# A change to a kernel

A Trainium2 kernel in Tile for eight cores. Each change is traced through the code before it is run; then its result is given, and at the end why.

## The inputs

From the reference program:

~~~python
kernel_name = 'mk_hybrid_d1_jaxref_r8_c690c8'
~~~

The reference program's inputs, by name, type and shape, before any split over the cores:

~~~text
L0_attn_a_x: bfloat16 [1, 1024, 256]
L0_attn_a_Wqkv: bfloat16 [256, 768]
L0_attn_a_Wo: bfloat16 [256, 256]
L0_attn_b_W_c: bfloat16 [256, 64]
L0_attn_b_W_cp: bfloat16 [256, 192]
L0_attn_b_W_qc: bfloat16 [192, 2048]
L0_attn_b_W_qr: bfloat16 [192, 1024]
L0_attn_b_W_kc: bfloat16 [64, 2048]
L0_attn_b_W_kr: bfloat16 [256, 64]
L0_attn_b_W_v: bfloat16 [64, 2048]
L0_attn_b_W_o: bfloat16 [2048, 256]
L0_attn_b_W_idx: bfloat16 [256, 1024]
L0_attn_b_W_gate: bfloat16 [256, 8]
L0_attn_b_W_sq: bfloat16 [128, 128]
L0_attn_b_W_sk: bfloat16 [128, 128]
L0_attn_b_W_sv: bfloat16 [128, 128]
L0_attn_b_W_iout: bfloat16 [128, 256]
L0_ffn_w_fc: bfloat16 [1024, 256]
L0_ffn_w_proj: bfloat16 [256, 1024]
~~~

## The kernel

This version passes the check below.

~~~python
import math
import numpy as np
from concourse import bass, mybir
from concourse.kernels.custom_comms.mesh import tile_mesh_einops_device
A = mybir.AluOpType
F = mybir.ActivationFunctionType
X = mybir.AxisListType.X
bf = mybir.dt.bfloat16
f32 = mybir.dt.float32
CORES = ("core_a", "core_b", "hbm")
GROUPS = [list(range(8))]
NEG = -1.0e30
QB, QEPS = 128.0, 1e-6
def input_shard_spec():
    c = CORES
    return {
        "L0_attn_a_x": (None, c, None),
        "L0_attn_b_W_qc": (None, c),
        "L0_attn_b_W_qr": (None, c),
        "L0_attn_b_W_kc": (None, c),
        "L0_attn_b_W_v": (None, c),
        "L0_attn_b_W_o": (c, None),
        "L0_attn_b_W_idx": (None, c),
        "L0_ffn_w_fc": (c, None),
        "L0_ffn_w_proj": (None, c),
    }
def _rope_tables():
    inv = 1.0 / 10000.0 ** (np.arange(0, 64, 2)[:32].astype(np.float32) / 64)
    fr = np.outer(np.arange(1024, dtype=np.float32), inv)
    cos, sin = np.cos(fr).T, np.sin(fr).T
    c2 = np.concatenate([cos, cos], 0)
    s2 = np.concatenate([-sin, sin], 0)
    t = np.concatenate([c2, s2], 1)
    return np.concatenate([t, t], 0).astype(np.float32)
ET = mybir.EngineType
def kernel(tc, ins, outs):
    nc = tc.nc
    out = outs[0]
    from contextlib import ExitStack
    with ExitStack() as ctx:
        cp = ctx.enter_context(tc.sbuf_pool(name="const", bufs=1))
        wp = ctx.enter_context(tc.sbuf_pool(name="work", bufs=3))
        pp = ctx.enter_context(tc.sbuf_pool(name="probs", bufs=4))
        ps_s = ctx.enter_context(tc.psum_pool(name="ps_s", bufs=2))
        ps_t = ctx.enter_context(tc.psum_pool(name="ps_t", bufs=3))
        ps_o = ctx.enter_context(tc.psum_pool(name="ps_o", bufs=1))
        sched = ExitStack()
        ctx.push(sched)
        sched.enter_context(tc.manual_schedule(engines={ET.PE, ET.Activation, ET.DVE, ET.SP, ET.Pool}))
        P = lambda n: ins["L0_attn_b_" + n][:, :]
        def sb(name, shape, dt=bf):
            return cp.tile(shape, dt, name=name)
        def wt(name, shape, dt=bf, tag=None):
            return wp.tile(shape, dt, name=name, tag=tag or name)
        def mbank(name, shape, dt=f32):
            return ps_t.tile(shape, dt, name=name, tag="t")
        def vcopy(o, i):
            nc.vector.tensor_copy(out=o, in_=i)
        def acopy(o, i, scale=1.0):
            nc.scalar.activation(out=o, in_=i, func=F.Copy, scale=scale)
        def mm(o, l, r, start, stop):
            nc.tensor.matmul(o, lhsT=l, rhs=r, start=start, stop=stop)
        x0 = sb("x0", [128, 256])
        nc.sync.dma_start(out=x0[:], in_=ins["L0_attn_a_x"][0])
        eye_d = nc.inline_tensor(np.eye(128, dtype=np.float32), name="eye128")
        idf = sb("idf", [128, 128], f32)
        nc.scalar.dma_start(out=idf[:], in_=eye_d[:])
        pid = nc.sync.partition_id()
        wq = sb("wq", [128, 2, 3, 32])
        wqkv = ins["L0_attn_a_Wqkv"]
        for j in range(3):
            nc.sync.dma_start(
                out=wq[:, :, j, :],
                in_=wqkv[:, bass.ds(pid * 32 + 256 * j, 32)].rearrange("(k p) c -> p k c", p=128))
        wff = sb("wff", [128, 2, 256])
        nc.scalar.dma_start(out=wff[:, 0, :], in_=ins["L0_ffn_w_fc"][:, :])
        nc.scalar.dma_start(out=wff[:, 1, :].rearrange("p (t o) -> p t o", t=2),
                            in_=ins["L0_ffn_w_proj"].rearrange("(t p) o -> p t o", p=128))
        def load(name, shape, src):
            t = sb(name, shape)
            nc.sync.dma_start(out=t[:], in_=src)
            return t
        wqr0 = load("wqr0", [128, 128], P("W_qr")[0:128, :])
        wqr1 = load("wqr1", [64, 128], P("W_qr")[128:192, :])
        wkr = load("wkr", [128, 2, 64], P("W_kr").rearrange("(k p) c -> p k c", p=128))
        wc = load("wc", [128, 2, 64], P("W_c").rearrange("(k p) c -> p k c", p=128))
        wqc0 = load("wqc0", [128, 256], P("W_qc")[0:128, :])
        wqc1 = load("wqc1", [64, 256], P("W_qc")[128:192, :])
        wkc = load("wkc", [64, 256], P("W_kc"))
        wv = load("wv", [64, 256], P("W_v"))
        wcp = load("wcp", [128, 2, 192], P("W_cp").rearrange("(k p) c -> p k c", p=128))
        woa = load("woa", [128, 2, 256], ins["L0_attn_a_Wo"].rearrange("(k p) c -> p k c", p=128))
        wo = load("wo", [128, 2, 256], P("W_o").rearrange("(h p) c -> p h c", p=128))
        wg = load("wg", [128, 2, 8], P("W_gate").rearrange("(k p) c -> p k c", p=128))
        rope_d = nc.inline_tensor(_rope_tables(), name="ropetab")
        rope_v = rope_d.rearrange("p (a t) -> p a t", a=2)
        rto = sb("rto", [128, 2, 128], f32)
        nc.sync.dma_start(out=rto[:], in_=rope_v[:, :, bass.ds(pid * 128, 128)])
        rt = sb("rt", [128, 2, 1024], f32)
        nc.sync.dma_start(out=rt[:], in_=rope_v)
        widx = load("widx", [128, 2, 128], P("W_idx").rearrange("(k p) c -> p k c", p=128))
        wsm = sb("wsm", [128, 4, 128])
        for j, n in enumerate(["W_sq", "W_sk", "W_sv"]):
            nc.sync.dma_start(out=wsm[:, j, :], in_=P(n))
        nc.sync.dma_start(out=wsm[:, 3, :], in_=P("W_iout")[:, 0:128])
        own_d = nc.inline_tensor(np.tile(np.arange(64, dtype=np.float32), (8, 1)), name="ownid")
        own8 = sb("own8", [8, 8], f32)
        nc.sync.dma_start(out=own8[:], in_=own_d[:, bass.ds(pid * 8, 8)])
        tok_d = nc.inline_tensor(np.arange(1, 129, dtype=np.float32).reshape(128, 1), name="tokid")
        tok = sb("tok", [128, 1], f32)
        nc.sync.dma_start(out=tok[:], in_=tok_d[:])
        zero = sb("zero", [128, 512])
        nc.vector.memset(zero[:], 0.0)
        onesf = sb("onesf", [128, 128], f32)
        nc.vector.memset(onesf[:], 1.0)
        mhalf = sb("mhalf", [128, 1], f32)
        nc.vector.memset(mhalf[:], -0.5)
        sgn = sb("sgn", [128, 4], f32)
        nc.vector.memset(sgn[:, 0:2], 1.0)
        nc.vector.memset(sgn[:, 2:4], -1.0)
        onesb = sb("onesb", [128, 128])
        nc.vector.memset(onesb[:], 1.0)
        wqp = sb("wqp", [128, 2, 2, 4, 32])
        nc.vector.memset(wqp[:], 0.0)
        va = sb("va", [128, 8, 2, 17])
        nc.vector.memset(va[:], 1.0)
        kpack = sb("kpack", [128, 322])
        nc.vector.memset(kpack[:, 320:322], 1.0)
        mrow = sb("mrow", [128, 1024])
        nc.gpsimd.memset(mrow[:], 0.0)
        nc.gpsimd.affine_select(out=mrow[:, 896:1024], in_=mrow[:, 896:1024], pattern=[[-1, 128]],
                                compare_op=A.is_ge, fill=NEG, base=0, channel_multiplier=1)
        qz = [sb("qz0", [128, 1024]), sb("qz1", [128, 1024])]
        for t in qz:
            nc.gpsimd.memset(t[:], 0.0)
        kTa = sb("kTa", [128, 1024])
        nc.vector.memset(kTa[64:128, :], 0.0)
        nc.vector.memset(kTa[64:65, :], 1.0)
        idb = sb("idb", [128, 128])
        vcopy(idb[:], idf[:])
        def sbank(name, shape, dt=f32):
            return ps_s.tile(shape, dt, name=name, tag="s")
        def tbank(name, shape, dt=f32):
            return ps_t.tile(shape, dt, name=name, tag="t")
        def warm(n, bank=tbank, cols=512):
            t = bank("warm", [128, cols])
            for _ in range(n):
                mm(t[:], zero[:, 0:128], zero[:, 0:cols], True, True)
        warm(9)
        def meanvar(x_ap, nm):
            st = wt(nm + "s", [128, 6], f32, "bns")
            nc.vector.bn_stats(out=st[:], in_=x_ap)
            mv = wt(nm + "mv", [128, 2], f32, "mv")
            nc.vector.bn_aggr(out=mv[:], in_=st[:])
            return mv
        def rsqrt(v_ap, eps, nm, c=1.0):
            t = wt(nm + "e", [128, 1], f32, "rse")
            nc.vector.tensor_scalar(out=t[:], in0=v_ap, scalar1=c, scalar2=eps, op0=A.mult, op1=A.add)
            r = wt(nm + "r", [128, 1], f32, "rsr")
            nc.gpsimd.tensor_tensor(out=r[:], in0=t[:], in1=mhalf[:], op=A.pow)
            return r
        def transposes(pt, src, n):
            for j in range(n):
                nc.tensor.transpose(pt[:, j, :], in_=src(j), identity=idb[:])
        def gather(dst, src, pat, stream=None):
            tile_mesh_einops_device(tc, dst, src, repeat=pat, replica_groups=GROUPS, stream=stream)
        mv = meanvar(x0[:], "ln0")
        r0 = rsqrt(mv[:, 1:2], 1e-5, "ln0")
        xn = sb("xn", [128, 256])
        nc.vector.tensor_scalar(out=xn[:], in0=x0[:], scalar1=mv[:, 0:1], scalar2=r0[:], op0=A.subtract, op1=A.mult)
        pt = mbank("ptx", [128, 2, 128], bf)
        transposes(pt, lambda j: xn[:, j * 128:(j + 1) * 128], 2)
        xT = sb("xT", [128, 2, 128])
        vcopy(xT[:], pt[:])
        warm(6)
        xTall = sb("xTall", [128, 8, 2, 128])
        gather(xTall[:], xT[:], "R p k t -> S p R k t")
        gsum = sb("gsum", [128, 2], f32)
        for j in range(2):
            junk = wt("gj", [128, 256])
            nc.scalar.activation(out=junk[:], in_=wff[:, j, :], func=F.Abs, accum_out=gsum[:, j:j + 1])
        gsall = sb("gsall", [128, 8, 2], f32)
        gather(gsall[:], gsum[:], "R p k -> S p R k", "b")
        for j in range(2):
            nc.vector.tensor_scalar_mul(
                out=wqp[:, :, j, 0:2, 0:16],
                in0=wq[:, :, j, :].rearrange("p k (h c) -> p k h c", h=2), scalar1=0.25 if j == 0 else 1.0)
        gam = sb("gam", [128, 3, 2], f32)
        gfc, gpj = gam[:, 0, 0:1], gam[:, 0, 1:2]
        tlo = sb("tlo", [128, 2, 256]); thi = sb("thi", [128, 2, 256])
        wpk = sb("wpk", [128, 512])
        wall = sb("wall", [128, 8, 512])
        fills = []
        held = []
        def filler(pe=None, post=None):
            fills.append((pe, post))
        def step():
            while held:
                held.pop()()
            if fills:
                pe, post = fills.pop(0)
                if pe:
                    pe()
                if post:
                    held.append(post)
        hold = {}
        def g_pe():
            gst = wt("gst", [128, 2], f32)
            nc.vector.reduce_sum(out=gst[:], in_=gsall[:].rearrange("p r k -> p k r"), axis=X)
            hold["g"] = mbank("pg", [128, 2])
            mm(hold["g"][:], onesf[:], gst[:], True, True)
        def g_post():
            acopy(gam[:, 0, :], hold["g"][:], 1.0 / 262144)
            nc.gpsimd.tensor_scalar(out=gam[:, 1, :], in0=gam[:, 0, :], scalar1=1e-6, scalar2=0.5, op0=A.add, op1=A.mult)
            nc.gpsimd.tensor_scalar(out=gam[:, 2, :], in0=gam[:, 0, :], scalar1=1e-6, scalar2=-0.5, op0=A.add, op1=A.mult)
            for j in range(2):
                nc.gpsimd.tensor_scalar(out=thi[:, j, :], in0=wff[:, j, :], scalar1=gam[:, 1, j:j + 1], scalar2=None, op0=A.is_gt)
                nc.gpsimd.tensor_scalar(out=tlo[:, j, :], in0=wff[:, j, :], scalar1=gam[:, 2, j:j + 1], scalar2=None, op0=A.is_lt)
            nc.gpsimd.tensor_tensor(out=thi[:], in0=thi[:], in1=tlo[:], op=A.subtract)
        def t_pe():
            hold["t"] = mbank("ptw", [128, 4, 128], bf)
            transposes(hold["t"], lambda j: thi[:, j // 2, (j % 2) * 128:(j % 2) * 128 + 128], 4)
        def t_post():
            vcopy(wpk[:], hold["t"][:].rearrange("p a b -> p (a b)"))
            gather(wall[:], wpk[:], "R p c -> S p R c", "b")
        sc = 1.0 / math.sqrt(192.0)
        wqT = sb("wqT", [128, 2, 320])
        R0 = sb("R0", [128, 384]); R1 = sb("R1", [64, 384])
        wcpT0 = sb("wcpT0", [128, 2, 128]); wcpT1 = sb("wcpT1", [64, 2, 128])
        wqa = sb("wqa", [128, 2, 384])
        wka = sb("wka", [128, 2, 4, 64])
        wcd = sb("wcd", [128, 2, 2, 64])
        wvo = sb("wvo", [128, 256])
        wvoall = sb("wvoall", [128, 8, 256])
        def ropecols(a, b, src, nh):
            s = src.rearrange("p (h d two) -> p h two d", h=nh, two=2)
            nc.gpsimd.tensor_copy(out=a.rearrange("p (h two d) -> p h two d", h=nh, two=2), in_=s)
            b = b.rearrange("p (h two d) -> p h two d", h=nh, two=2)
            nc.gpsimd.tensor_copy(out=b[:, :, 0, :], in_=s[:, :, 1, :])
            nc.gpsimd.tensor_copy(out=b[:, :, 1, :], in_=s[:, :, 0, :])
        def f_pool():
            ropecols(R0[:, 128:256], R0[:, 256:384], wqr0[:], 2)
            ropecols(R1[:, 128:256], R1[:, 256:384], wqr1[:], 2)
            for k in range(2):
                ropecols(wka[:, k, 0, :], wka[:, k, 2, :], wkr[:, k, :], 1)
            nc.gpsimd.tensor_copy(out=wka[:, :, 1, :], in_=wka[:, :, 0, :])
            nc.gpsimd.tensor_copy(out=wka[:, :, 3, :], in_=wka[:, :, 2, :])
            for d in range(2):
                nc.gpsimd.tensor_copy(out=wcd[:, :, d, :], in_=wc[:])
            nc.gpsimd.tensor_tensor(out=wof[:], in0=wo[:, 0, :], in1=wo[:, 1, :], op=A.add)
        def f_wqT():
            pt = hold["wqT"] = tbank("pwt", [128, 2, 320], bf)
            for h in range(2):
                hs = slice(h * 128, h * 128 + 128)
                nc.tensor.transpose(pt[:, h, 0:128], in_=wqc0[:, hs], identity=idb[:])
                nc.tensor.transpose(pt[:, h, 128:192], in_=wqc1[:, hs], identity=idb[0:64, 0:64])
                nc.tensor.transpose(pt[:, h, 192:256], in_=wkc[:, hs], identity=idb[0:64, 0:64])
                nc.tensor.transpose(pt[:, h, 256:320], in_=wv[:, hs], identity=idb[0:64, 0:64])
        def f_R():
            pr = hold["R"] = tbank("pr", [128, 256])
            for h in range(2):
                o = (1 - h) * 64
                mm(pr[:, o:o + 64], wqT[:, h, 0:128], wqT[:, h, 192:256], True, True)
                mm(pr[0:64, 128 + o:192 + o], wqT[:, h, 128:192], wqT[:, h, 192:256], True, True)
        def f_R_post():
            acopy(R0[:, 0:128], hold["R"][:, 0:128])
            acopy(R1[:, 0:128], hold["R"][0:64, 128:256])
        def f_cpT():
            pt = hold["cp"] = tbank("pcp", [128, 2, 2, 128], bf)
            for k in range(2):
                nc.tensor.transpose(pt[:, 0, k, :], in_=wcp[:, k, 0:128], identity=idb[:])
                nc.tensor.transpose(pt[0:64, 1, k, :], in_=wcp[:, k, 128:192], identity=idb[:])
        def f_cpT_post():
            acopy(wcpT0[:], hold["cp"][:, 0])
            acopy(wcpT1[:], hold["cp"][0:64, 1])
        def f_wqa(k):
            pr = hold["qa"] = mbank("pr2", [128, 384])
            mm(pr[:], wcpT0[:, k, :], R0[:], True, False)
            mm(pr[:], wcpT1[:, k, :], R1[:], False, True)
        def f_wvo():
            pr = hold["vo"] = mbank("pr3", [128, 256])
            for h in range(2):
                mm(pr[h * 64:h * 64 + 64, :], wqT[:, h, 256:320], wo[:, h, :], True, True)
        wsT = sb("wsT", [128, 3, 128])
        BT = sb("BT", [128, 128], f32)
        GT = sb("GT", [128, 128], f32)
        GW = sb("GW", [128, 256])
        wof = sb("wof", [128, 256], f32)
        widxT = sb("widxT", [128, 2, 128], f32)
        WB = sb("WB", [128, 2, 128])
        def f_sp0():
            hold["s0"] = tbank("psw", [128, 5, 128], bf)
            transposes(hold["s0"], lambda j: wsm[:, j, :] if j < 3 else widx[:, j - 3, :], 5)
        def f_sp0_post():
            acopy(wsT[:], hold["s0"][:, 0:3, :])
            acopy(widxT[:], hold["s0"][:, 3:5, :])
        def f_wb():
            hold["wb"] = tbank("pwb", [128, 2, 128])
            for k in range(2):
                mm(hold["wb"][:, k, :], widxT[:, k, :], BT[:], True, True)
        def f_sp1():
            pr = hold["s1"] = mbank("psb", [128, 256])
            mm(pr[:, 0:128], wsT[:, 1, :], wsT[:, 0, :], True, True)
            mm(pr[:, 128:256], wsm[:, 3, :], wsT[:, 2, :], True, True)
        def f_sp1_post():
            acopy(BT[:], hold["s1"][:, 0:128], 1.0 / math.sqrt(128.0))
            acopy(GT[:], hold["s1"][:, 128:256], 0.125)
        def f_sp2():
            hold["s2"] = mbank("psg", [128, 256])
            mm(hold["s2"][:], GT[:], wof[:], True, True)
        def attention(order, qn, kn, kblk, dv, vaug, orow, post, mode, augq=None):
            units = [(t, h) for t in order for h in range(2)]
            n = len(units)
            S, SM, NM, PR, PT, PS = {}, {}, {}, {}, {}, {}
            ND = {}
            po = {}
            later = []
            def e_s(i):
                t, h = units[i]
                S[i] = ps_s.tile([128, 1024], f32, name="s", tag="s")
                nk = (t + 1) * 128
                for c in range(0, nk, 512):
                    w = min(512, nk - c)
                    mm(S[i][:, c:c + w], qn(t, h), kn(h, c // 512, w), True, True)
            def e_max(i):
                t, h = units[i]
                nk = (t + 1) * 128
                if mode(t, h) == "T":
                    SM[i] = wt("smb", [128, 1024], bf)
                    NM[i] = wt("nmb", [128, 1], bf)
                else:
                    SM[i] = wt("sm", [128, 1024], f32)
                    NM[i] = wt("nm", [128, 1], f32)
                nc.vector.tensor_tensor_reduce(out=SM[i][:, 0:nk], in0=S.pop(i)[:, 0:nk], in1=mrow[:, 1024 - nk:],
                                               scale=-1.0, scalar=-NEG, op0=A.add, op1=A.min, accum_out=NM[i][:])
                if augq is None and i >= 4 and mode(t, h) == "T":
                    ND[i] = wt("ndb", [128, 128], bf)
                    nc.gpsimd.tensor_tensor(out=ND[i][:], in0=mrow[:, 896:1024], in1=NM[i][:].to_broadcast([128, 128]),
                                            op=A.add)
            def e_aug(i):
                t, h = units[i]
                if augq is None or t < 4:
                    return
                pa = mbank("pa", [1, 128])
                mm(pa[:], NM[i][:], idb[:], True, True)
                acopy(augq(t, h), pa[:])
            def e_st(i, b):
                t, h = units[i]
                if mode(t, h) != "T" or b > t:
                    return
                w = min(4, t + 1 - b)
                p = ps_t.tile([128, 4, 128], f32, name="st", tag="t")
                aug = augq is not None and t >= 4
                nd = i in ND and b + w == t + 1
                m = 0 if aug else w - nd
                if m:
                    nc.tensor.matmul(p[:, 0:m, :], lhsT=NM[i][:].to_broadcast([128, 128]),
                                     rhs=idb[:].unsqueeze(1).to_broadcast([128, m, 128]), start=True, stop=False,
                                     skip_group_check=True)
                for kb in range(b, b + w):
                    nc.tensor.matmul(p[:, kb - b, :], lhsT=kblk(kb, h), rhs=qn(t, h), start=m == 0 and kb == b,
                                     stop=(kb == b + w - 1 and kb != t), skip_group_check=True)
                if b + w == t + 1:
                    nc.tensor.matmul(p[:, t - b, :], lhsT=ND[i][:] if nd else mrow[:, 896:1024], rhs=idb[:], start=False,
                                     stop=True, skip_group_check=True)
                PT.setdefault(i, []).append(p)
            def e_exp(i):
                t, h = units[i]
                if mode(t, h) == "T":
                    return
                nk = (t + 1) * 128
                PR[i] = wt("pr_", [128, 1024])
                nc.scalar.activation(out=PR[i][:, 0:nk], in_=SM.pop(i)[:, 0:nk], func=F.Exp, bias=NM.pop(i)[:], scale=-1.0)
            def e_t(i):
                t, h = units[i]
                if mode(t, h) == "T":
                    PS[i] = pp.tile([128, 8, 128], bf, name="pT", tag="pT")
                    for b, p in zip(range(0, t + 1, 4), PT.pop(i)):
                        w = min(4, t + 1 - b)
                        nc.scalar.activation(out=PS[i][:, b:b + w, :], in_=p[:, 0:w, :], func=F.Exp)
                    return
                PT[i] = ps_t.tile([128, 8, 128], bf, name="pt", tag="t")
                p = PR.pop(i)
                transposes(PT[i], lambda j: p[:, j * 128:(j + 1) * 128], t + 1)
            def e_ev(i):
                t, h = units[i]
                if mode(t, h) == "T":
                    return
                PS[i] = pp.tile([128, 8, 128], bf, name="pT", tag="pT")
                (acopy if mode(t, h) == "A" else vcopy)(PS[i][:, 0:t + 1, :], PT.pop(i)[:, 0:t + 1, :])
            def e_pv(i):
                t, h = units[i]
                if h == 0:
                    po[t] = (ps_s if t == order[-1] else ps_o).tile([128, 2, dv + 1], f32, name="po",
                                                                    tag="s" if t == order[-1] else "o")
                p = PS.pop(i)
                for kb in range(t + 1):
                    mm(po[t][:, h, :], p[:, kb, :], vaug(kb, h), kb == 0, kb == t)
            def e_norm(i):
                t, h = units[i]
                if h == 0:
                    return
                rc = wt("rc", [128, 2, 1], f32)
                nc.vector.reciprocal(out=rc[:], in_=po[t][:, :, dv:dv + 1])
                nc.vector.tensor_tensor(out=orow(t), in0=po.pop(t)[:, :, 0:dv], in1=rc[:].to_broadcast([128, 2, dv]),
                                        op=A.mult)
                later.append(t)
            stages = [(e_s, 0), (e_t, 3), (e_ev, 4), (lambda i: e_st(i, 0), 2), (e_exp, 2), (lambda i: e_st(i, 4), 2),
                      (e_norm, 6), (e_pv, 5), (e_max, 1)]
            if augq is not None:
                stages = [(e_s, 0), (e_t, 4), (e_aug, 2), (lambda i: e_st(i, 0), 3), (lambda i: e_st(i, 4), 3),
                          (e_pv, 6), (e_max, 1), (e_norm, 7)]
            st = lambda i: (e_st(i, 0), e_st(i, 4))
            for i in range(n + 1):
                while augq is not None and held:
                    held.pop()()
                for f, lag in stages:
                    if 0 <= i - lag < n:
                        f(i - lag)
                while later:
                    post(later.pop(0))
                step()
            if augq is None:
                e_t(n - 2)
            else:
                st(n - 2)
                e_t(n - 3)
                e_pv(n - 5)
            st(n - 1)
            if augq is not None:
                e_t(n - 2)
            e_norm(n - 5)
            e_pv(n - 4)
            step()
            e_t(n - 1)
            e_pv(n - 3)
            e_norm(n - 3)
            post(later.pop(0))
            e_pv(n - 2)
            e_pv(n - 1)
            step()
            e_norm(n - 1)
            warm(1, sbank)
            post(later.pop(0))
            warm(1, sbank)
            post(later.pop(0))
        def proj(half):
            cs = slice(half * 512, half * 512 + 512)
            p = {}
            for j in (1, 0):
                p[j] = (ps_t if half else ps_s).tile([128, 512], f32, name="pq", tag="t" if half else "s")
                for k in range(2):
                    mm(p[j][:], wqp[:, k, j].rearrange("p a b -> p (a b)"), xTall[:, half * 4:half * 4 + 4, k, :], k == 0, k == 1)
            (acopy if half else vcopy)(kTa[0:64, cs], p[1][0:64, :])
            acopy(qz[0][0:32, cs], p[0][0:32, :])
            (acopy if half else vcopy)(qz[1][32:64, cs], p[0][32:64, :])
        pvh = {}
        def v_half(b):
            def pe():
                pv = pvh[b] = mbank("pv", [128, 4, 32])
                for t in range(4):
                    for k in range(2):
                        mm(pv[:, t, :], xTall[:, b + t, k, :], wq[:, k, 2, :], k == 0, k == 1)
            def post():
                acopy(va[:, b:b + 4, :, 0:16], pvh[b][:].rearrange("p t (h c) -> p t h c", h=2))
            filler(pe, post)
        oa = sb("oa", [128, 8, 32])
        proj(0)
        proj(1)
        filler()
        filler()
        v_half(0)
        v_half(4)
        filler(g_pe, g_post)
        filler(None, f_pool)
        for _ in range(7):
            filler()
        filler(t_pe, t_post)
        ORDER = [1, 3, 5, 7, 6, 4, 2, 0]
        attention(ORDER,
                  lambda t, h: qz[h][:, t * 128:t * 128 + 128],
                  lambda h, c, w: kTa[:, c * 512:c * 512 + w],
                  lambda kb, h: kTa[:, kb * 128:kb * 128 + 128],
                  16, lambda kb, h: va[:, kb, h, :],
                  lambda t: oa[:, t, :].rearrange("p (h c) -> p h c", h=2), lambda t: None,
                  lambda t, h: "T", lambda t, h: qz[h][64:65, t * 128:t * 128 + 128])
        while fills or held:
            step()
        warm(3)
        nc.scalar.preload_act_table(F.Gelu)
        sched.close()
        ctx.enter_context(tc.manual_schedule(engines={ET.PE, ET.Activation, ET.DVE, ET.SP}))
        oaall = sb("oaall", [128, 8, 32])
        tile_mesh_einops_device(tc, oaall[:], oa[:], rearrange="R p S c -> S p R c", replica_groups=GROUPS)
        oT = sb("oT", [128, 2, 128])
        oa2 = oaall[:].rearrange("p r c -> p (r c)")
        pt = sbank("pto", [128, 2, 128], bf)
        transposes(pt, lambda j: oa2[:, j * 128:(j + 1) * 128], 2)
        vcopy(oT[:], pt[:])
        px = sbank("px", [128, 256])
        for k in range(2):
            mm(px[:], oT[:, k, :], woa[:, k, :], k == 0, k == 1)
        x1 = sb("x1", [128, 256], f32)
        CL = (QB - QEPS) / QB
        def ffn(px, res, x, dst, nm, before, after):
            ex0 = wt(nm + "ex0", [128, 2], f32, "ex0")
            nc.vector.tensor_tensor_reduce(out=x[:], in0=px, in1=res, scale=1.0, scalar=NEG, op0=A.add, op1=A.max,
                                           accum_out=ex0[:, 0:1])
            st = wt(nm + "s", [128, 6], f32, "bns")
            nc.vector.bn_stats(out=st[:], in_=x[:])
            jk0 = wt(nm + "jk0", [128, 256], bf, "jk0")
            nc.vector.tensor_scalar(out=jk0[:], in0=x[:], scalar1=-1.0, scalar2=None, op0=A.mult, op1=A.max,
                                    accum_out=ex0[:, 1:2])
            mv = wt(nm + "mv", [128, 2], f32, "mv")
            nc.vector.bn_aggr(out=mv[:], in_=st[:])
            sg0 = wt(nm + "sg0", [128, 2], f32, "sg0")
            nc.vector.tensor_scalar(out=sg0[:], in0=sgn[:, 1:3], scalar1=mv[:, 0:1], scalar2=-1.0, op0=A.mult, op1=A.mult)
            r12 = rsqrt(mv[:, 1:2], 1e-11, nm + "1", c=1.0 + 1e-6)
            am = wt(nm + "am", [128, 1], f32, "am")
            nc.vector.tensor_tensor_reduce(out=sg0[:], in0=sg0[:], in1=ex0[:], scale=1.0, scalar=0.0, op0=A.add, op1=A.max,
                                           accum_out=am[:])
            s1 = wt(nm + "s1", [128, 1], f32, "s1")
            nc.gpsimd.tensor_tensor(out=s1[:], in0=r12[:], in1=gfc, op=A.mult)
            nc.gpsimd.tensor_tensor(out=s1[:], in0=s1[:], in1=am[:], op=A.mult)
            qa = wt(nm + "qa", [128, 1], f32, "qa")
            nc.vector.reciprocal(out=qa[:], in_=am[:])
            y = wt(nm + "y", [128, 256], bf, "y")
            nc.vector.tensor_scalar(out=y[:], in0=x[:], scalar1=mv[:, 0:1], scalar2=qa[:], op0=A.subtract, op1=A.mult)
            before()
            def clip(o, i):
                nc.vector.tensor_scalar(out=o, in0=i, scalar1=-CL, scalar2=CL, op0=A.max, op1=A.min)
            pt = sbank("pty", [128, 2, 128], bf)
            transposes(pt, lambda j: y[:, j * 128:(j + 1) * 128], 2)
            yT = wt(nm + "yT", [128, 2, 128], bf, "yT")
            clip(yT[:], pt[:])
            gl = wt(nm + "g", [128, 1024], bf, "gl")
            gs = wt(nm + "gs", [128, 2], f32, "gsum")
            ex = wt(nm + "ex", [128, 4], f32, "ex")
            jk = wt(nm + "jk", [128, 1024], bf, "jk")
            nm2 = wt(nm + "m2", [128, 1], f32, "m2")
            for n in range(2):
                ns = slice(n * 512, n * 512 + 512)
                ph = ps_s.tile([128, 512], f32, name=nm + "h", tag="s")
                for k in range(2):
                    mm(ph[:], yT[:, k, :], wall[:, 4 * n:4 * n + 4, k * 128:k * 128 + 128], k == 0, k == 1)
                nc.scalar.activation(out=gl[:, ns], in_=ph[:], func=F.Gelu, scale=s1[:], accum_out=gs[:, n:n + 1])
                nc.vector.tensor_scalar(out=jk[:, ns], in0=gl[:, ns], scalar1=1.0, scalar2=None, op0=A.mult, op1=A.max,
                                        accum_out=ex[:, n:n + 1])
                if n == 1:
                    nc.vector.tensor_scalar(out=nm2[:], in0=gs[:, 0:1], scalar1=gs[:, 1:2], scalar2=-1.0 / 1024,
                                            op0=A.add, op1=A.mult)
                nc.vector.tensor_scalar(out=jk[:, ns], in0=gl[:, ns], scalar1=-1.0, scalar2=None, op0=A.mult, op1=A.max,
                                        accum_out=ex[:, 2 + n:3 + n])
            sq = wt(nm + "sq", [128, 1], f32, "sq")
            jk2 = wt(nm + "jk2", [128, 1024], bf, "jk2")
            nc.scalar.activation(out=jk2[:], in_=gl[:], func=F.Square, bias=nm2[:], accum_out=sq[:])
            after()
            sg = wt(nm + "sg", [128, 4], f32, "sg")
            nc.vector.tensor_scalar(out=sg[:], in0=sgn[:], scalar1=nm2[:], scalar2=None, op0=A.mult)
            am2 = wt(nm + "am2", [128, 1], f32, "am2")
            nc.vector.tensor_tensor_reduce(out=sg[:], in0=sg[:], in1=ex[:], scale=1.0, scalar=0.0, op0=A.add, op1=A.max,
                                           accum_out=am2[:])
            qa2 = wt(nm + "qa2", [128, 1], f32, "qa2")
            nc.vector.reciprocal(out=qa2[:], in_=am2[:])
            y2 = wt(nm + "y2", [128, 1024], bf, "y2")
            y2T = wt(nm + "y2T", [128, 8, 128], bf, "y2T")
            pj = ps_o.tile([128, 256], f32, name=nm + "pj", tag="o")
            pts = []
            for g in range(2):
                nc.vector.tensor_scalar(out=y2[:, g * 512:g * 512 + 512], in0=gl[:, g * 512:g * 512 + 512], scalar1=nm2[:],
                                        scalar2=qa2[:], op0=A.add, op1=A.mult)
                pt = sbank(nm + "pt", [128, 4, 128], bf)
                transposes(pt, lambda j: y2[:, (4 * g + j) * 128:(4 * g + j + 1) * 128], 4)
                pts.append(pt)
            s2 = wt(nm + "s2", [128, 1], f32, "s2")
            nc.gpsimd.tensor_scalar(out=s2[:], in0=sq[:], scalar1=1.0 / 1024, scalar2=1e-6, op0=A.mult, op1=A.add)
            nc.gpsimd.tensor_tensor(out=s2[:], in0=s2[:], in1=mhalf[:], op=A.pow)
            nc.gpsimd.tensor_tensor(out=s2[:], in0=s2[:], in1=gpj, op=A.mult)
            nc.gpsimd.tensor_tensor(out=s2[:], in0=s2[:], in1=am2[:], op=A.mult)
            for g in range(2):
                clip(y2T[:, 4 * g:4 * g + 4, :], pts[g][:])
                for k in range(4 * g, 4 * g + 4):
                    mm(pj[:], y2T[:, k, :], wall[:, k, 256:512], k == 0, k == 7)
            nc.vector.scalar_tensor_tensor(out=dst[:], in0=pj[:], scalar=s2[:], in1=x[:], op0=A.mult, op1=A.add)
        x2 = sb("x2", [128, 256], f32)
        def before1():
            f_cpT()
            f_wqT()
            f_cpT_post()
            acopy(wqT[:], hold["wqT"][:])
            warm(4, sbank)
        def after1():
            nc.scalar.preload_act_table(F.Exp)
            warm(4, sbank)
            f_R()
            f_sp0()
            f_wvo()
            warm(2, sbank)
            f_R_post()
            f_sp0_post()
            acopy(wvo[:], hold["vo"][:])
        ffn(px[:], x0[:], x1, x2, "f1", before1, after1)
        gather(wvoall[:], wvo[:], "R p c -> S p R c", "b")
        for h in range(2):
            f_wqa(h)
            acopy(wqa[:, h, :], hold["qa"][:], sc)
        f_sp1()
        f_sp1_post()
        warm(5, sbank)
        mv = meanvar(x2[:], "ln3")
        r3 = rsqrt(mv[:, 1:2], 1e-5, "ln3")
        x3h = sb("x3h", [128, 256])
        nc.vector.tensor_scalar(out=x3h[:], in0=x2[:], scalar1=mv[:, 0:1], scalar2=r3[:], op0=A.subtract, op1=A.mult)
        pt = sbank("ptx3", [128, 2, 128], bf)
        transposes(pt, lambda j: x3h[:, j * 128:(j + 1) * 128], 2)
        x3T = sb("x3T", [128, 2, 128])
        vcopy(x3T[:], pt[:])
        x3all = sb("x3all", [128, 8, 2, 128])
        gather(x3all[:], x3T[:], "R p k t -> S p R k t")
        pk = ps_s.tile([128, 512], f32, name="pk", tag="s")
        for j, w in enumerate((wka[:, :, 0:2, :], wka[:, :, 2:4, :], wcd[:])):
            w = w.rearrange("p k d c -> p k (d c)")
            for k in range(2):
                mm(pk[:, j * 128:j * 128 + 128], w[:, k, :], x3T[:, k, :], k == 0, k == 1)
        for k in range(2):
            mm(pk[:, 384:448], x3T[:, k, :], wc[:, k, :], k == 0, k == 1)
        t1 = wt("t1k", [128, 128], f32)
        nc.vector.tensor_tensor(out=t1[:], in0=pk[:, 0:128], in1=rto[:, 0, :], op=A.mult)
        t2 = wt("t2k", [128, 128], f32)
        nc.vector.tensor_tensor(out=t2[:], in0=pk[:, 128:256], in1=rto[:, 1, :], op=A.mult)
        nc.vector.tensor_tensor(out=kpack[0:64, 0:128], in0=t1[0:64, :], in1=t2[0:64, :], op=A.add)
        nc.vector.tensor_tensor(out=kpack[64:128, 128:256], in0=t1[64:128, :], in1=t2[64:128, :], op=A.add)
        acopy(kpack[64:128, 0:128], pk[64:128, 256:384])
        acopy(kpack[0:64, 128:256], pk[0:64, 256:384])
        acopy(kpack[:, 256:320], pk[:, 384:448])
        kall = sb("kall", [128, 8, 322])
        gather(kall[:], kpack[:], "R p f -> S p R f", "b")
        x3f = sb("x3f", [128, 256], f32)
        nc.vector.tensor_scalar(out=x3f[:], in0=x2[:], scalar1=mv[:, 0:1], scalar2=r3[:], op0=A.subtract, op1=A.mult)
        x3l = sb("x3l", [128, 256])
        nc.vector.tensor_tensor(out=x3l[:], in0=x3f[:], in1=x3h[:], op=A.subtract)
        f_sp2()
        f_wb()
        acopy(GW[:], hold["s2"][:])
        acopy(WB[:], hold["wb"][:])
        warm(2, sbank)
        pt = mbank("ptl", [128, 2, 128], bf)
        transposes(pt, lambda j: x3l[:, j * 128:(j + 1) * 128], 2)
        x3lT = sb("x3lT", [128, 2, 128])
        acopy(x3lT[:], pt[:])
        qT = [sb("qT0", [128, 1024]), sb("qT1", [128, 1024])]
        pqa = ps_s.tile([128, 2, 512], f32, name="pqa", tag="s")
        pqs = {(0, j): pqa[:, j, :] for j in range(2)}
        pqs[0, 2] = tbank("pq", [128, 512])[:]
        def q_pe(half, j):
            if half:
                pqs[half, j] = tbank("pq", [128, 512])[:]
            o = (128, 256, 0)[j]
            for k in range(2):
                mm(pqs[half, j], wqa[:, k, o:o + 128], x3all[:, half * 4:half * 4 + 4, k, :], k == 0, k == 1)
        qt = {}
        def q_mul(half, j, lo=0, hi=512):
            if (half, j) not in qt:
                qt[half, j] = wt("t%d" % (j + 1), [128, 512], bf)
            o = half * 512
            nc.vector.tensor_tensor(out=qt[half, j][:, lo:hi], in0=pqs[half, j][:, lo:hi], in1=rt[:, j, o + lo:o + hi], op=A.mult)
        def q_add(half, h, lo=0, hi=512):
            r = slice(h * 64, h * 64 + 64)
            o = half * 512
            (nc.gpsimd if h and o + lo else nc.vector).tensor_tensor(out=qT[h][r, o + lo:o + hi], in0=qt[half, 0][r, lo:hi], in1=qt[half, 1][r, lo:hi], op=A.add)
        def q_lat(half, lo=0, hi=512):
            for h in range(2):
                r = slice(64 - h * 64, 128 - h * 64)
                acopy(qT[h][r, half * 512 + lo:half * 512 + hi], pqs[half, 2][r, lo:hi])
        for j in range(3):
            q_pe(0, j)
        pg = mbank("pgate", [8, 128])
        for i, src in enumerate((x3T, x3lT)):
            for k in range(2):
                mm(pg[:], wg[:, k, :], src[:, k, :], i == 0 and k == 0, i == 1 and k == 1)
        gown = sb("gown", [8, 128], f32)
        warm(1, lambda name, shape: ps_o.tile(shape, f32, name=name, tag="o"))
        q_lat(0, 0, 256)
        acopy(gown[:], pg[:])
        q_lat(0, 256, 512)
        for j in range(2):
            q_mul(0, j, 0, 256)
        for h in range(2):
            q_add(0, h, 0, 256)
        for j in range(2):
            q_mul(0, j, 256, 512)
        topl = sb("topl", [8, 8], f32)
        cand = sb("cand", [8, 8, 8], f32)
        lix = sb("lix", [8, 8], mybir.dt.uint32)
        def s0():
            nc.vector.max(out=topl[:], in_=gown[:])
            gather(cand[:], topl[:], "R p t -> S p R t", "b")
        cand2 = cand[:].rearrange("p r t -> p (r t)")
        lif = sb("lif", [8, 8], f32)
        top = sb("top", [8, 8], f32)
        tix = sb("tix", [8, 8], mybir.dt.uint32)
        hit = sb("hit", [8, 8, 8], f32)
        slot = sb("slot", [8, 8], f32)
        dg = sb("dg", [8, 8, 8])
        oh = sb("oh", [128, 64])
        selp = sb("selp", [128, 8, 2, 8])
        selall = sb("selall", [128, 8, 2, 8])
        selx = sb("selx", [128, 2, 8])
        selsu = sb("selsu", [128, 2, 8])
        sel, su = selsu[:, 0, :], selsu[:, 1, :]
        smx = sb("smx", [8, 1], f32)
        sp = sb("sp", [8, 8], f32)
        sl = sb("sl", [8, 1], f32)
        zz = sb("zz", [128, 8], f32)
        zs = sb("zs", [128, 1])
        iosum = sb("iosum", [128, 2], f32)
        dio = sb("dio", [128, 2, 128])
        def s1():
            nc.vector.max(out=top[:], in_=cand2)
            nc.vector.max_index(out=lix[:], in_max=topl[:], in_values=gown[:])
            nc.vector.max_index(out=tix[:], in_max=top[:], in_values=cand2)
        def s2():
            nc.vector.tensor_tensor(out=hit[:], in0=tix[:].unsqueeze(2).to_broadcast([8, 8, 8]),
                                    in1=own8[:].unsqueeze(1).to_broadcast([8, 8, 8]), op=A.is_equal)
            nc.vector.tensor_scalar_add(out=lif[:], in0=lix[:], scalar1=1.0)
            nc.gpsimd.tensor_tensor(out=hit[:], in0=hit[:], in1=lif[:].unsqueeze(1).to_broadcast([8, 8, 8]), op=A.mult)
        def s3():
            nc.vector.reduce_sum(out=slot[:], in_=hit[:], axis=X)
            nc.gpsimd.tensor_tensor(out=dg[:], in0=slot[:].unsqueeze(1).to_broadcast([8, 8, 8]),
                                    in1=idf[0:8, 0:8].unsqueeze(2).to_broadcast([8, 8, 8]), op=A.mult)
        def s5():
            hold["x"] = mbank("pix", [128, 64])
            mm(hold["x"][:], onesb[0:8, :], dg[:].rearrange("p a b -> p (a b)"), True, True)
        def s5p():
            nc.vector.tensor_scalar(out=oh[:], in0=hold["x"][:], scalar1=tok[:], scalar2=None, op0=A.is_equal)
        def s6():
            hold["l"] = mbank("psl", [128, 128])
            for k in range(2):
                mm(hold["l"][:, k * 64:k * 64 + 64], x3h[:, k * 128:k * 128 + 128], oh[:], True, True)
        def s6p():
            acopy(selp[:].rearrange("p s k i -> p k s i"), hold["l"][:].rearrange("p (k s i) -> p k s i", k=2, s=8))
            tile_mesh_einops_device(tc, selall[:], selp[:], rearrange="R p S k i -> S p R k i", replica_groups=GROUPS,
                                    stream="b")
        def s7():
            with nc.allow_low_precision("one core in eight holds each token, the rest are zeros"):
                nc.vector.reduce_sum(out=selx[:], in_=selall[:].rearrange("p r k i -> p k i r"), axis=X)
        def s8():
            hold["i"] = mbank("pi", [128, 2, 8])
            for j, w in enumerate((widx, WB)):
                for k in range(2):
                    mm(hold["i"][:, j, :], w[:, k, :], selx[:, k, :], k == 0, k == 1)
        def s10():
            hold["S"] = mbank("pS", [8, 8])
            mm(hold["S"][:], sel, su, True, True)
        def s10p():
            nc.vector.reduce_max(out=smx[:], in_=hold["S"][:], axis=X, negate=True)
            nc.scalar.activation(out=sp[:], in_=hold["S"][:], func=F.Exp, bias=smx[:], accum_out=sl[:])
        def s11():
            nc.vector.reciprocal(out=sl[:], in_=sl[:])
        def s12():
            hold["w"] = mbank("pw", [128, 8])
            mm(hold["w"][:], sl[:].to_broadcast([8, 128]), sp[:], True, True)
        def s12p():
            nc.vector.tensor_tensor(out=zz[:], in0=hold["w"][:], in1=sel, op=A.mult)
            with nc.allow_low_precision("eight terms, summed in fp32 and rounded once"):
                nc.vector.reduce_sum(out=zs[:], in_=zz[:], axis=X)
        def s13():
            hold["io"] = mbank("pio", [128, 2])
            for k in range(2):
                mm(hold["io"][:, k:k + 1], GW[:, k * 128:k * 128 + 128], zs[:], True, True)
        def s13p():
            vcopy(obT[:, :, 64:66], hold["io"][:].unsqueeze(1).to_broadcast([128, 8, 2]))
        def s14():
            nc.vector.reduce_sum(out=iosum[:], in_=oball[:, :, 64:66].rearrange("p r c -> p c r"), axis=X)
            for j in range(2):
                nc.vector.tensor_scalar(out=dio[:, j, :], in0=idb[:], scalar1=iosum[:, j:j + 1], scalar2=None, op0=A.mult)
        qa32 = sb("qa32", [128, 512], f32)
        def q_mul_pool():
            qt[1, 0] = wt("t1", [128, 512], bf)
            acopy(qa32[:], pqs[1, 0])
            nc.gpsimd.tensor_tensor(out=qt[1, 0][:], in0=qa32[:], in1=rt[:, 0, 512:1024], op=A.mult)
        filler(lambda: (q_pe(1, 0), q_add(0, 0, 256, 512), q_add(0, 1, 256, 512)), lambda: (s0(), q_mul_pool()))
        filler(lambda: q_pe(1, 1), lambda: q_mul(1, 1))
        filler(lambda: q_pe(1, 2), lambda: (q_lat(1), q_add(1, 0), q_add(1, 1), s1(), s2()))
        gap = (None, None)
        for pe, post in (gap, (s3, None), (s5, s5p), gap, (s6, s6p), gap, gap, (s7, None),
                         (s8, lambda: vcopy(selsu[:], hold["i"][:])), gap, gap,
                         (s10, lambda: (s10p(), s11())), gap, (s12, s12p), gap, (s13, s13p)):
            filler(pe, post)
        ob = sb("ob", [128, 8, 128])
        obT = sb("obT", [128, 8, 66], f32)
        obTb = obT[:].bitcast(bf)
        group = []
        def post(t):
            group.append(t)
            if len(group) == 2 or t in (0, 2):
                ts = sorted(group)
                group.clear()
                while held:
                    held.pop()()
                pt = mbank("pob", [128, len(ts), 128], bf)
                transposes(pt, lambda j: ob[:, ts[j], :], len(ts))
                acopy(obTb[:, ts[0]:ts[-1] + 1:2, 0:128], pt[:])
        KT = [kall[:, :, 0:128], kall[:, :, 128:256]]
        attention(ORDER, lambda t, h: qT[h][:, t * 128:t * 128 + 128],
                  lambda h, c, w: KT[h][:, c * 4:c * 4 + w // 128, :],
                  lambda kb, h: KT[h][:, kb, :],
                  64, lambda kb, h: kall[:, kb, 256:321],
                  lambda t: ob[:, t, :].rearrange("p (h c) -> p h c", h=2), post, lambda t, h: "V" if t in (4, 6, 7) and h else "T")
        while fills or held:
            step()
        oball = sb("oball", [128, 8, 66], f32)
        tile_mesh_einops_device(tc, oball[:], obT[:], rearrange="R p S t -> S p R t", replica_groups=GROUPS)
        nc.scalar.preload_act_table(F.Gelu)
        warm(5)
        px = sbank("px3", [128, 256])
        oballb = oball[:].bitcast(bf)
        for r in range(8):
            nc.tensor.matmul(px[:], lhsT=oballb[:, r, 0:128], rhs=wvoall[:, r, :], start=(r == 0), stop=False,
                             skip_group_check=True)
        s14()
        for j in range(2):
            nc.tensor.matmul(px[:, j * 128:j * 128 + 128], lhsT=onesb[:], rhs=dio[:, j, :], start=False, stop=(j == 1),
                             skip_group_check=True)
        x3 = sb("x3", [128, 256], f32)
        x4 = sb("x4", [128, 256])
        ffn(px[:], x2[:], x3, x4, "f2", lambda: warm(10), lambda: warm(10, sbank))
        fin = sb("fin", [128, 8, 256])
        ov = out[0].rearrange("(r p) f -> p r f", p=128)
        for i, eng in enumerate((nc.sync, nc.scalar)):
            ps = slice(i * 64, i * 64 + 64)
            gather(fin[ps], x4[ps], "R p c -> S p R c", "b" if i else None)
            eng.dma_start(out=ov[ps], in_=fin[ps])
~~~

## The check

Each version is built for the chip and then run in the instruction-level simulator with its race detector on. The run must end, and the outputs must be finite and agree with the reference within bounds. A version can fail by a data race, a semaphore race, a deadlock, NaN or inf, wrong values, a read of memory that it has not written, or a refusal by the build. The simulator fills memory that was never written with NaN and refuses most reads of bytes that still belong to an earlier tile. Tile gives a tile its slot at its first write; tiles of one tag take their slots in the order in which the code first writes them, while other ready work may be reordered; a deadlock over slots is found when the kernel is built.

## Change 1, to the kernel above

~~~diff
--- before.py
+++ after.py
@@ -396,6 +396,10 @@
                 p = PS.pop(i)
                 for kb in range(t + 1):
                     mm(po[t][:, h, :], p[:, kb, :], vaug(kb, h), kb == 0, kb == t)
+            def e_post(i):
+                if units[i][0] in later:
+                    later.remove(units[i][0])
+                    post(units[i][0])
             def e_norm(i):
                 t, h = units[i]
                 if h == 0:
@@ -405,8 +409,8 @@
                 nc.vector.tensor_tensor(out=orow(t), in0=po.pop(t)[:, :, 0:dv], in1=rc[:].to_broadcast([128, 2, dv]),
                                         op=A.mult)
                 later.append(t)
-            stages = [(e_s, 0), (e_t, 3), (e_ev, 4), (lambda i: e_st(i, 0), 2), (e_exp, 2), (lambda i: e_st(i, 4), 2),
-                      (e_norm, 6), (e_pv, 5), (e_max, 1)]
+            stages = [(e_pv, 5), (e_norm, 5), (e_s, 0), (e_t, 3), (e_ev, 4), (e_post, 6), (lambda i: e_st(i, 0), 2), (e_exp, 2), (lambda i: e_st(i, 4), 2),
+                      (e_max, 1)]
             if augq is not None:
                 stages = [(e_s, 0), (e_t, 4), (e_aug, 2), (lambda i: e_st(i, 0), 3), (lambda i: e_st(i, 4), 3),
                           (e_pv, 6), (e_max, 1), (e_norm, 7)]
@@ -417,8 +421,6 @@
                 for f, lag in stages:
                     if 0 <= i - lag < n:
                         f(i - lag)
-                while later:
-                    post(later.pop(0))
                 step()
             if augq is None:
                 e_t(n - 2)
@@ -429,13 +431,14 @@
             st(n - 1)
             if augq is not None:
                 e_t(n - 2)
-            e_norm(n - 5)
+                e_norm(n - 5)
             e_pv(n - 4)
             step()
             e_t(n - 1)
             e_pv(n - 3)
             e_norm(n - 3)
-            post(later.pop(0))
+            while len(later) > 1:
+                post(later.pop(0))
             e_pv(n - 2)
             e_pv(n - 1)
             step()
~~~

### Trace

1. The diff, hunk by hunk.
 - Hunk 1 adds `e_post(i)`: it tests `later`, removes t and calls `post`. No new buffer; through `post` it touches `pob` (ps_t, tag "t", 3 slots), `ob` and `obTb`.
 - Hunk 2 rewrites the `stages` list of the second attention: `e_pv` 5 and `e_norm` 5 come first, and `e_post` 6 comes after `e_ev`. It touches `po` (ps_o, tag "o", 1 slot) and pT (4 slots).
 - Hunk 3 removes the in-loop `while later: post(...)` for both attentions.
 - Hunk 4 puts the tail's `e_norm(n - 5)` under `augq is not None`, and replaces one `post` with `while len(later) > 1`.

2. `e_post` timing. Does it meet a t that is already normalised, and does every t get posted once? There are 16 units, with t = ORDER[i//2], h = i%2.
 - At i=6, `e_norm(1)` appends t=1. Later in the same trip `e_post(0)` sees units[0][0]=1 in `later` and posts it. At i=7, `e_post(1)` finds nothing.
 - At i=12, `e_norm(7)` appends 7 and `e_post(6)` posts 7.
 - At i=16, the last trip, `e_norm(11)` appends 4 and `e_post(10)` posts 4.
 The loop posts 1, 3, 5, 7, 6, 4 and leaves `later` empty.

3. Tail of the second attention. `e_norm(11)` already ran at i=16, so the guarded call must be skipped, because `po.pop(4)` a second time would fail; the guard skips it. `e_pv` covered units 0 to 11 in the loop, and the tail gives 12, 13, 14, 15. `e_norm(13)` makes `later` = [2], so `while len(later) > 1` does nothing. `e_norm(15)` makes it [2, 0], and the two final `post(later.pop(0))` calls handle 2 and 0. No pop meets an empty list.

4. Groups in `post`: [1,3], [5,7], [4,6], [2], [0]. The slices 1:4:2, 5:8:2, 4:7:2, 2:3:2 and 0:1:2 cover all eight rows of `obTb`. The final gather's source is complete.

5. The first attention loses its in-loop posts. Does `later` end wrongly? `e_norm` at lag 7 reaches unit 9, leaving [1,3,5,7,6]. The tail adds 4 and 2, the while loop drains to [2], `e_norm(15)` adds 0, and two pops follow. Its `post` is `lambda t: None`, so the time of the calls does not matter. Its stage list and `e_norm(n - 5)` are unchanged.

6. The single `po` slot. `e_pv` at h=0 creates `po[t]`; the previous t must have been read. At i=7, `e_pv(2)` creates `po[3]`; `e_norm(1)` read `po[1]` at i=6. At i=15, `e_pv(10)` creates `po[4]` after `e_norm(9)` at i=14. In the tail, `e_pv(12)` follows `e_norm(11)` of i=16. `e_norm` at h=0 returns at once, so no half-filled `po` is popped. For t=0 `po` uses tag "s": S(14) and S(15) are read by `e_max` at i=15 and i=16, before `e_pv(14)`. No cycle.

7. Does `e_pv(i-5)`, now first in a trip, find `PS`? T units fill it in `e_t` two trips earlier. V units (7, 9, 11) fill it in `e_ev` one trip earlier: `e_ev(11)` at i=15, `e_pv(11)` at i=16. Reads of pT move earlier, so four slots hold fewer live tiles: after `e_t(15)` the live ones are 13, 14, 15.

8. VectorE now runs `e_norm(i-5)` ahead of `e_ev` and `e_max(i-1)`. It waits for TensorE's `e_pv(i-5)`, which opens the trip and whose inputs come from previous trips. `e_s(i)` needs the slot freed by `e_max(i-2)`, in the previous trip. The `pob` transposes need `ob` from `e_norm`, which precedes them. Every arrow goes back in the written order.

9. The flush inside `post`: it runs `held` before the scores of the trip instead of after. Trips with a flushing group are i=8, 12, 16.
 - Step 7 issued `s6`, so i=8 flushes `s6p`, whose `mm` is already written. Its gather on stream "b" comes earlier, and no other gather crosses it.
 - Step 11 issued `s8`; i=12 flushes `vcopy(selsu[:], hold["i"][:])`, with `selx` reduced at step 10 and `pi` written at step 11.
 - Step 15 is a gap, so i=16 flushes nothing. `s10p` was flushed in step 15.
 Step 16 issues `s12`, whose `sl` and `sp` are ready; step 17 flushes it. Step 18 issues `s13`, and `post(2)` flushes `s13p` into `obT[:, :, 64:66]` before the gather, as needed.

10. Tag "t" slots: `pob` now precedes the two `st` tiles. Can three slots lock?
 - i=8: before `pob` are st(5,0), st(5,4) and `psl`. `e_t(5)` on ScalarE frees the first two and `s6p` frees the third, all written before `pob`. st(6,0) and st(6,4) take the next slots.
 - i=10: PT(7), st(8,0), st(8,4) replace `pob` and st(6,·), released by the i=8 copy and by `e_t(6)` at i=9.
 - i=12: `pi`, PT(9), `pob`, st(10,0), st(10,4). The `selsu` copy frees `pi`, and the `acopy` to `obTb` frees `pob`. Even if st(10,4) got PT(9)'s slot, `e_ev(9)` at i=13 needs only the finished transposes, and VectorE reaches it through `e_max(11)`, whose scores were issued at i=11. No cycle either way.
 - i=14 and 15: PT(11), st(12,0), `pS`, st(13,0); `e_ev(11)` at i=15 and step 15's flush free theirs.
 - i=16: `pob`, st(14,0), `pw`; `e_t(12)`, `s10p` and `e_t(13)` have freed the slots.
 The order never needs a release that waits on a blocked tile.

11. PSUM sharing. The Trainium skill's PSUM page warns that two engines on one bank and quadrant collide. `po`'s TensorE writes and `e_norm`'s VectorE read are now adjacent, but the read names `po[t][:, :, 0:dv]`, a tracked dependency on both halves, and the next `po` write waits for that slot's release. `start` flags and accumulation order within each `po` are unchanged, so values do not move.

12. Weighing. No operand, shape or dtype is new, and no space is added. The riskiest new access is the `pob` transposes in the trip of their own `e_norm`, with the early `held` flush; it is closed by `e_norm` standing second in `stages`, before `e_post`, and by `while held: held.pop()()` meeting only work issued in an earlier step. The forecast is a pass, with the tag "t" order as the remaining doubt.

Verdict before the run: it passes the check (chance of passing: 92 in 100).

### Result

The version passed the check.

## Why change 1 passed

A near version deadlocked:

~~~text
concourse.bass_interp.DeadlockException: Deadlock detected!
Tile pob_1359 (needed by I-1360, InstMatmult from kernel.py::164) is waiting for a slot of tag 't' of pool 'ps_t' (bufs=3); all of that tag's slots are held by pt_1338, st_1346, st_1352.
If the tiles on a line above must be live at the same time, raise bufs= for their tag or give some of them another tag.
Core 0, ins I-1361, InstMatmult from kernel.py::164 deadlocked waiting for instruction I-1360, InstMatmult from kernel.py::164 to start in instruction I-1361
Core 0, ins I-1362, InstActivation from kernel.py::60 deadlocked waiting for instruction I-1360, InstMatmult from kernel.py::164 to complete in instruction I-1362
[cut]
~~~

From that version to this one:

~~~diff
--- before.py
+++ after.py
@@ -397,4 +397,8 @@
                 for kb in range(t + 1):
                     mm(po[t][:, h, :], p[:, kb, :], vaug(kb, h), kb == 0, kb == t)
+            def e_post(i):
+                if units[i][0] in later:
+                    later.remove(units[i][0])
+                    post(units[i][0])
             def e_norm(i):
                 t, h = units[i]
@@ -406,5 +410,5 @@
                                         op=A.mult)
                 later.append(t)
-            stages = [(e_pv, 5), (e_norm, 5), (e_s, 0), (e_t, 3), (e_ev, 4), (lambda i: e_st(i, 0), 2), (e_exp, 2), (lambda i: e_st(i, 4), 2),
+            stages = [(e_pv, 5), (e_norm, 5), (e_s, 0), (e_t, 3), (e_ev, 4), (e_post, 6), (lambda i: e_st(i, 0), 2), (e_exp, 2), (lambda i: e_st(i, 4), 2),
                       (e_max, 1)]
             if augq is not None:
@@ -418,6 +422,4 @@
                     if 0 <= i - lag < n:
                         f(i - lag)
-                while later:
-                    post(later.pop(0))
                 step()
             if augq is None:
~~~

The riskiest place is the slot order of `ps_t` tag "t" (three slots) at i=12. There `e_t(9)` writes `pt`, `e_st` writes two `st` tiles for unit 10 (t=4), and `post` needs a `pob` for t=5 and 7.

The near version posted at the end of the trip, in `while later: post(later.pop(0))`. `pob` was then fourth, behind exactly what the message lists: pt_1338, st_1346, st_1352. The `st` readers are the exps of `e_t(10)` at i=13. They sit on ScalarE behind the copy from `pob` (likely I-1362), which waits for the blocked transposes. The `pt` reader, `e_ev(9)`, writes pT(9). The code first writes pT(10), in `e_t(10)` of the same trip, so pT(9) gets no slot before it. No holder can be released.

Here `(e_post, 6)` stands before both `e_st` entries, so the order is `pt`, `pob`, `st`, `st`. `pi` is freed by the flushed copy to `selsu`, and `pob` by its own copy, which needs only finished transposes. Both `st` tiles then get slots. The rule, from the check's text, is that a tag's tiles take slots in the order of their first writes in the code. That an engine named in `manual_schedule` keeps its written order is not in that text; it is read from the call's name, and the deadlock agrees with it.

On a chip. No chip run of this version is shown, and a pass in the simulator leaves that open.

The trace in hindsight. The forecast was right; step 10 decided it, by listing tag "t" with `pob` ahead of both `st` tiles.

Step 9, "it runs `held` before the scores of the trip", is false: `(e_s, 0)` precedes `(e_post, 6)`, so the flush comes after `e_s(i)` and before the `e_st` tiles.

Step 10, "`e_ev(9)` at i=13 needs only the finished transposes", is false: it also needs a pT slot, and pT(10) is first written before pT(9), by `e_t(10)`. The case stays safe because `pob`'s slot is free by then, and because the first exp of `e_t(10)` needs, besides a pT slot, st(10,0) but not st(10,4).

Step 12 ranks the `ob` dependency as riskiest; the near run shows it was the slot order. It also calls the `pob` transposes in the trip of their own `e_norm` a new access, which is false: the old loop ran `post` at the end of that same trip. The pass settles the doubt left on tag "t".

To carry over. When a change moves the first write of a tile in a shared tag, list that tag's tiles in written order for the fullest trip, and check that at least one holder's reader is not queued behind the waiting tile, counting the slot order of the tag that the reader writes.
